# A change to a kernel

A Trainium2 kernel in Tile. Each change is traced through the code before it is run; then its result is given, and at the end why.

## The inputs

From the reference program:

~~~python
kernel_name = 'mk_cond_resid_d1_seqx_r2_c37050'
_drawn_inputs = setup_inputs
def setup_inputs(seed: int=0):
    np.random.seed(seed)
    _w = jnp.asarray
    def _rec_inputs():
        import jax
        import jax.numpy as jnp
        _rk = jax.random.key(seed)
        x = 7.22e-05 + 1 * jax.random.normal(jax.random.fold_in(_rk, 1), (8, 512, 1024), jnp.float32)
        _lenS = 512 - jax.random.randint(jax.random.fold_in(_rk, 7), (8,), 0, max(1, 512 // 4) + 1, jnp.int32)
        _lenS2 = 512 - jax.random.randint(jax.random.fold_in(_rk, 8), (8,), 0, max(1, 512 // 4) + 1, jnp.int32)
        cond_2048 = jax.random.bernoulli(jax.random.fold_in(_rk, 11), 0.5063, (8, 1024)).astype(jnp.float32)
        return (x, cond_2048)
    x, cond_2048 = _rec_inputs()
    def _L0_cond_setup():
        import jax, jax.numpy as jnp
        import numpy as np
        NH = 8
        NEG = -1e+30
        key = jax.random.key(seed)
        k1, k2, k3, k4 = jax.random.split(key, 4)
        B, D, T = (4, 512, 1024)
        x = jax.random.normal(k1, (B, D, T), dtype=jnp.float32)
        mask = jax.random.randint(k2, (B, T), 0, 2).astype(jnp.float32)
        lim = float(np.sqrt(6.0 / (D + D)))
        Wq = jax.random.uniform(k3, (D, D), dtype=jnp.float32, minval=-lim, maxval=lim)
        Wo = jax.random.uniform(k4, (D, D), dtype=jnp.float32, minval=-lim, maxval=lim)
        return {'x': x, 'mask': mask, 'Wq': Wq, 'Wo': Wo}
    _L0_cond_all = _L0_cond_setup()
    _L0_cond_in = {k: v for k, v in _L0_cond_all.items() if k in ('Wq', 'Wo')}
    del _L0_cond_all
    return {'x': x, 'cond_2048': cond_2048, 'L0_cond_Wq': _L0_cond_in['Wq'], 'L0_cond_Wo': _L0_cond_in['Wo']}
def setup_inputs(seed=0):
    import zlib
    import numpy as np
    out = dict(_drawn_inputs(seed))
    spreads = {}
    factors = {}
    for name, (base, spread) in spreads.items():
        noise = np.random.default_rng([zlib.crc32(name.encode()), seed]).standard_normal(out[name].shape)
        drawn = base * np.exp(spread * noise) if base else spread * noise
        out[name] = jnp.asarray(drawn.astype(out[name].dtype))
    for name, factor in factors.items():
        out[name] = (out[name] * factor).astype(out[name].dtype)
    return out
~~~

## The kernel

This version passes the check below. Parts that the changes do not touch are left out, as marked.

~~~python
import math
from collections import defaultdict, deque
from contextlib import ExitStack
import concourse.bass as bass
import concourse.tile as tile
from concourse import mybir
from concourse.masks import make_identity
from concourse._compat import with_exitstack
F32 = mybir.dt.float32
I32 = mybir.dt.int32
AF = mybir.ActivationFunctionType
ALU = mybir.AluOpType
AX = mybir.AxisListType
PSUM = bass.MemoryType.PSUM
DRAM = bass.MemoryType.DRAM
# ... lines 16 to 18 left out
Q = 32
SHORT = 544
LONG = 576
TINY = 1e-26
@with_exitstack
def attention_of_all_tokens(ctx, tc, x, mask, out, ident, wqT, woT):
    nc = tc.nc
    B, D, T = x.shape
    P = 128
    DK = D // NH
    SCALE = 1.0 / math.sqrt(DK)
    ND = D // P
    NT = T // P
    NB = 512
    NN = T // NB
    G = NB // P
    A = P // Q
    sb = ctx.enter_context(tc.tile_pool(name="gsb", bufs=2))
    ps = ctx.enter_context(tc.tile_pool(name="gps", bufs=2, space=PSUM))
    dr = ctx.enter_context(tc.tile_pool(name="gdr", bufs=2, space=DRAM))
    def bank(name):
        return ps.tile([P, NB], F32, tag="t", name=name, bufs=4)
    xs, cqs, ncs, npens = {}, {}, {}, {}
    def load_batch(b):
        xs[b] = []
# ... lines 44 to 64 left out
        nm = f"{b}_{pr}"
# ... lines 66 to 98 left out
    def spread(b, pr, h):
        if (b, pr) not in vds:
            return
        v4 = sb.tile([P, DK, T // Q], F32, tag="v4", name=f"v4_{b}_{pr}_{h}", bufs=2)
        for a in range(A):
            nc.sync.dma_start(
                v4[a * Q : (a + 1) * Q, :, :].rearrange("i (d j) b -> i d (j b)", d=2),
                vds[b, pr][h * DK : (h + 1) * DK, :].rearrange("(d i) n -> i d n", i=Q),
            )
        v4s[b, pr, h] = v4
    es, rs, sums, ris, tes, rbs, cTs, avs = {}, {}, {}, {}, {}, {}, {}, {}
    def scores(u):
        b, pr, h, c = u
        nm = "%d_%d_%d_%d" % u
# ... lines 113 to 136 left out
        b, pr, h, c = u
# ... lines 138 to 140 left out
    def invert(head):
        ris[head] = sb.tile([P, NT], F32, tag="ri", name="ri_%d_%d_%d" % head)
        nc.vector.reciprocal(ris[head], sums.pop(head))
    def shares(head):
        b, pr, h = head
        nm = "%d_%d_%d" % head
        ri = ris.pop(head)
        pt = bank(f"pr_{nm}")
# ... lines 149 to 151 left out
        row = dr.tile([NT, P], F32, tag="row", name=f"row_{nm}")
        nc.sync.dma_start(row, rt)
        if h == 0:
            rbs[b, pr] = sb.tile([P, T], F32, tag="rb", name=f"rb_{nm}", bufs=1)
# ... lines 156 to 159 left out
    def attend(head, part):
        b, pr, h = head
        nm = "%d_%d_%d" % head
# ... lines 163 to 165 left out
        av = avs[head]
# ... lines 167 to 179 left out
        rows = slice(h * DK, (h + 1) * DK)
# ... lines 181 to 186 left out
                sb.tile([P, NB], F32, tag="cT", name=f"cT_{nm}_{n}", bufs=10) for n in range(NN)
# ... lines 188 to 197 left out
        for n in range(NN):
            cols = slice(n * NB, (n + 1) * NB)
# ... lines 200 to 207 left out
    def output(b, ec, n):
        nm = f"{b}_{ec}_{n}"
        cols = slice(n * NB, (n + 1) * NB)
        xr = sb.tile([P, NB], F32, tag="xr", name=f"xr_{nm}")
        nc.sync.dma_start(xr, x[b, ec * P : (ec + 1) * P, cols])
        po = bank(f"po_{nm}")
# ... lines 214 to 228 left out
    with tc.manual_schedule():
# ... lines 230 to 235 left out
        last = None
        for i in range(len(heads) + 1):
            head = heads[i] if i < len(heads) else None
            before = heads[i - 1] if i else None
            if head:
# ... lines 241 to 245 left out
                elif pr == ND - 2 and b + 1 < B:
                    load_batch(b + 1)
                    load_mask(b + 1)
            for s in range(NT // 2):
                for c in (2 * s, 2 * s + 1):
                    if head:
                        scores((*head, c))
                    if last:
                        turn(last)
                        if last[3] == NT - 1:
                            invert(last[:3])
                    last = (*head, c) if head else None
                if s in (1, 2) and before:
                    attend(before, s - 1)
                    if s == 2 and order.index(before[:2]) + 1 < len(order):
                        spread(*order[order.index(before[:2]) + 1], before[2])
# ... lines 262 to 266 left out
                if s == 0 and before:
                    shares(before)
        while outs:
            outs.popleft()()
def attention_of_kept_tokens(ctx, tc, x, mask, wq, wo, out, ident, wqT, woT, verdict, flag):
    nc = tc.nc
    B, D, T = x.shape
    P = 128
    DK = D // NH
    SCALE = 1.0 / math.sqrt(DK)
    ND = D // P
    NT = T // P
    NB = 512
    NN = T // NB
    G = NB // P
    A = P // Q
    NQ = 4
    NC = -(-LONG // P)
    LAST = NC - 1
    LP = LAST * P
    W = NC * P
    assert LP < SHORT < LONG == LP + DK and DK == P // 2
    NK = KH = END = 0
    sizes, places = [], []
    heads = [slice(h * DK, (h + 1) * DK) for h in range(2)]
    def fit_to(n):
        nonlocal NK, KH, END
        NK, KH, END = n, n // 2, n - LP
        assert DK % END == 0
        sizes[:] = [P] * LAST + [END]
        places[:] = [slice(END + c * P, END + (c + 1) * P) for c in range(LAST)] + [slice(0, END)]
    sb = ctx.enter_context(tc.tile_pool(name="fsb", bufs=2))
    ps = ctx.enter_context(tc.tile_pool(name="fps", bufs=2, space=PSUM))
    dr = ctx.enter_context(tc.tile_pool(name="fdr", bufs=2, space=DRAM))
    keep = ctx.enter_context(tc.tile_pool(name="keep", bufs=1))
    quadrant = keep.tile([P, A], F32, name="quadrant")
    within = keep.tile([P, Q], F32, name="within")
    key = keep.tile([P, NC], F32, name="key")
    kept = keep.tile([P, B], F32, name="kept")
    origin = keep.tile([P, B, NT], I32, name="origin")
    placed = keep.tile([P, B, NT], F32, name="placed")
    block_origin = keep.tile([P, NT], I32, name="block_origin")
# ... lines 309 to 315 stand in the diff
    homes = [keep.tile([B * NT, P], F32, name=f"home_{i}") for i in range(2)]
    seen = {}
    ranks = dr.tile([B * NT, P], F32, name="ranks", bufs=1)
    rows_of_x = [dr.tile([T + 1, D], F32, name=f"xd_{b}", bufs=1) for b in range(B)]
    def bank(name, tag="t"):
        return ps.tile([P, NB], F32, tag=tag, name=name, bufs=2)
    weights = {}
    xs, xbars, xmeans, xins, xcs, searches = {}, {}, {}, {}, {}, {}
    stores = [[], []]
    def load_piece(b, r, d, queue=None):
        if r == 0 and d == 0:
            xs[b] = []
        if d == 0:
            xs[b].append(sb.tile([P, ND, NB], F32, tag="x", name=f"x_{b}_{r}", bufs=NN))
        rows = x[b, d * P : (d + 1) * P, r * NB : (r + 1) * NB]
        (queue or nc.sync).dma_start(xs[b][r][:, d, :], rows)
    def turn_first(i):
        n = T // NQ
        if i == 0:
            seen["xt"] = sb.tile([P, D // Q, T // A], F32, tag="whole", name="xt_0", bufs=2)
        xt = seen["xt"].rearrange("p k n -> p (k n)").rearrange("p (k c) -> p k c", c=P)
        xt = xt[:, i * n // Q : (i + 1) * n // Q, :]
        r, at = divmod(i * n, NB)
        nc.vector.transpose(
            xt.rearrange("p k (d f) -> p k d f", d=ND),
            xs[0][r][:, :, at : at + n].rearrange("p d (k t) -> p k d t", t=Q),
        )
        for a in range(A):
            rows = rows_of_x[0][:T, a * P : (a + 1) * P]
            to = rows.rearrange("(a k t) c -> a t k c", a=A, t=Q)[i]
            (nc.sync, nc.gpsimd)[a % 2].dma_start(to, xt[a * Q : (a + 1) * Q, :, :])
    def turn(b, i):
        n = T // NQ
        r, at = divmod(i * n, NB)
        xt = sb.tile([P, n // Q, P], F32, tag="xt", name=f"xt_{b}_{i}", bufs=2)
        nc.vector.transpose(
            xt.rearrange("p k (d f) -> p k d f", d=ND),
            xs[b][r][:, :, at : at + n].rearrange("p d (k t) -> p k d t", t=Q),
        )
        def store():
            for a in range(A):
                rows = rows_of_x[b][:T, a * P : (a + 1) * P]
                if b < B - 1:
                    to = rows.rearrange("(k a t) c -> a t k c", a=A, t=Q)[i]
                else:
                    to = rows.rearrange("(a k t) c -> a t k c", a=A, t=Q)[i]
                nc.sync.dma_start(to, xt[a * Q : (a + 1) * Q, :, :])
        stores[1].append(store)
    def end_rows(b, queue=None):
        (queue or nc.gpsimd).dma_start(rows_of_x[b][T : T + 1, :], seen["zero"])
    def add_features(b, i):
        r, d = divmod(i, ND)
        if i == 0:
            xbars[b] = (sb if b else keep).tile([P, ND, NN], F32, tag=f"xbar_{min(b, 1)}", name=f"xbar_{b}")
        junk = sb.tile([P, NB], F32, tag="junka", name=f"junka_{b}_{i}", bufs=1)
        nc.scalar.activation(junk, xs[b][r][:, d, :], AF.Copy, accum_out=xbars[b][:, d, r : r + 1])
    def mean_of(b):
        total = sb.tile([P, ND], F32, tag="total", name=f"total_{b}")
        nc.vector.tensor_tensor(total, xbars[b][:, :, 0], xbars[b][:, :, 1], ALU.add)
        xmeans[b] = sb.tile([P, ND, A], F32, tag="mean", name=f"mean_{b}")
        nc.vector.tensor_tensor(
            xmeans[b],
            total.unsqueeze(2).to_broadcast([P, ND, A]),
            quadrant.unsqueeze(1).to_broadcast([P, ND, A]),
            ALU.mult,
        )
    def place_ranks(b):
        rank = sb.tile([P, T], F32, tag="rank", name=f"rank_{b}", bufs=1)
# ... lines 384 to 395 left out
    def search(b, i):
        rank, found, source = searches[b]
        junk = sb.tile([P, T], F32, tag="junk", name=f"junk_{b}_{i}", bufs=1)
# ... lines 399 to 404 left out
    def gather(b, i):
# ... lines 406 to 408 left out
        xin = sb.tile([P, D], F32, tag="xin", name=f"xin_{b}_{i}", bufs=NC)
        nc.gpsimd.indirect_dma_start(
            out=xin[:n, :],
            out_offset=None,
            in_=rows_of_x[b],
            in_offset=bass.IndirectOffsetOnAxis(ap=searches[b][2][:n, i : i + 1], axis=0),
        )
        xins[b].append(xin)
    def collect(b, i, tag="t", copy=None):
        n = sizes[i]
        xin = xins[b][i]
        pt = bank(f"xc_{b}_{i}", tag)
# ... lines 421 to 429 left out
        xcs[b] = sb.tile([P, ND, NK + 1], F32, tag="xc", name=f"xc_{b}", bufs=2)
# ... lines 431 to 436 left out
    qTs, qms, vs, tops, biases, shares = {}, {}, {}, {}, {}, {}
    pqs = {}
    def place_queries(pair):
        b, pr = pair
# ... lines 441 to 443 left out
        b, pr = pair
        place_queries(pair)
        for hf in range(2):
# ... lines 447 to 456 left out
    def project(pair, cross):
        b, pr = pair
        if not cross:
            place_queries(pair)
        for d in range(ND):
            for r in range(2):
                rows = slice(r * DK, (r + 1) * DK)
                hf = r ^ cross
                n = KH + hf
                for h in range(2):
                    at = pr * P + h * DK
# ... lines 468 to 478 left out
    def take_queries(pair):
        b, pr = pair
# ... lines 481 to 488 left out
        qms[pair] = sb.tile([P, 1], F32, tag="qm", name=f"qm_{b}_{pr}", bufs=4)
        nc.vector.tensor_copy(qms[pair], hi[:, KH : KH + 1])
    def turn_values(pair):
        nm = "%d_%d" % pair
        qT = qTs[pair]
        v = vs[pair] = sb.tile([P, NC, P], F32, tag="v", name=f"v_{nm}", bufs=2)
        pts = [bank(f"v_{nm}_{h}") for h in range(2)]
        for c in range(NC):
            for r in range(2):
                to = slice(r * DK, (r + 1) * DK)
                at = c * P + r * DK
# ... lines 500 to 517 left out
    def top_of(pair, sq):
        nm = "%d_%d" % pair
        lengths = sb.tile([P, 2 * NC], F32, tag="len", name=f"len_{nm}")
        nc.vector.tensor_reduce(
            lengths,
            sq.rearrange("p c (h d) -> p (c h) d", h=2),
            axis=AX.X,
# ... lines 525 to 528 left out
    def bias_of(pair):
        b, pr = pair
        nm = f"{b}_{pr}"
        pt = bank(f"top_{nm}")
# ... lines 533 to 539 left out
        b, pr = pair
        nm = f"{b}_{pr}"
# ... lines 542 to 545 left out
        shares[pair] = share
    es, rbs, cTs, avs, begun = {}, {}, {}, {}, set()
    reader, gate = [None, None], [None]
    behind = mybir.DependencyInfo(mybir.DependencyClass.Sync, mybir.DependencyReason.DATA)
    def note(read):
        reader[0] = reader[0] or read.ins.name
# ... lines 552 to 554 left out
    def pass_gate(mm):
        if gate[0]:
            tc.add_manual_dep(mm.ins, gate[0], behind, reason="other row tiles' banks")
            gate[0] = None
    def scores(pair, c):
        qT, nm = qTs[pair], "%d_%d_%d" % (*pair, c)
        acc = sums[pair[1] % 2]
        if c < LAST:
            e = sb.tile([P, 2, 2, KH], F32, tag="e", name=f"e_{nm}", bufs=4)
            s = [ps.tile([P, 2, NB], F32, tag="s", name=f"s_{nm}_{h}") for h in range(2)]
            for hf in range(2):
                for h in range(2):
                    for r in range(2):
                        to = slice(r * DK, (r + 1) * DK)
                        at = c * P + r * DK
                        nc.tensor.matmul(
                            s[h][to, hf, :KH],
                            qT[heads[h], at : at + DK],
                            qT[heads[h], hf * KH : (hf + 1) * KH],
# ... lines 574 to 576 left out
            of = [t[:, :, :KH] for t in s]
        else:
            e = sb.tile([P, 2, KH], F32, tag="el", name=f"el_{nm}")
            s = ps.tile([P, 2, NB], F32, tag="s", name=f"s_{nm}")
            for h in range(2):
                for hf in range(2):
                    to = slice(hf * DK, (hf + 1) * DK)
                    nc.tensor.matmul(
                        s[to, h, :KH],
                        qT[heads[h], LP : LP + DK],
                        qT[heads[h], hf * KH : (hf + 1) * KH],
# ... lines 588 to 590 left out
            of = [s[:, h, :KH] for h in range(2)]
        for h in range(2):
            act = nc.scalar.activation(
# ... lines 594 to 598 left out
                accum_out=acc[:, h, c : c + 1],
# ... lines 600 to 603 left out
    def weigh(pair, c, cross):
        v, e = vs[pair], es[pair, c]
        first = (pair, c) not in begun
        begun.add((pair, c))
        if c == 0 and first:
            avs[pair] = [bank("av_%d_%d_%d" % (*pair, hf), "av") for hf in range(2)]
        for r in range(2):
            rows = slice(r * DK, (r + 1) * DK)
            hf = r ^ cross
            for h in range(2):
                mm = nc.tensor.matmul(
                    avs[pair][hf][heads[h], :KH],
                    v[rows, c, heads[h]],
                    e[rows, h, hf, :] if c < LAST else e[rows, h, :],
                    start=(c == 0 and first),
                    stop=(c == LAST),
                )
                pass_gate(mm)
    def weigh_behind(pair, before, c):
        cross = c in (2, 4)
        if c == 0:
            if before:
                weigh(before, LAST - 1, cross)
                weigh(before, LAST, cross)
            return
        if c > 1:
            weigh(pair, c - 2, cross)
        weigh(pair, c - 1, cross)
# ... lines 632 to 669 stand in the diff
        nc.vector.tensor_copy(inv[:, :, LAST], acc[:, :, LAST])
        return inv
    def invert(pair):
        b, pr = pair
        inverses(pair)
        ri = ris[pr % 2]
        rt = sb.tile([P, Q], F32, tag="rt", name=f"rt_{b}_{pr}")
        nc.vector.transpose(rt, ri)
        row = dr.tile([2, NC, A, Q], F32, tag="row", name=f"row_{b}_{pr}")
        for a in range(A):
            nc.sync.dma_start(
                row[:, :, a, :].rearrange("h c j -> (h c) j"), rt[a * Q : a * Q + 2 * NC, :]
            )
        rb = sb.tile([P, W], F32, tag="rb", name=f"rb_{b}_{pr}")
        for h in range(2):
            nc.sync.dma_start(
                rb[h * DK : (h + 1) * DK, :],
# ... lines 687 to 692 stand in the diff
        nc.vector.tensor_tensor(end, end, rb[:, LP + DK : W], ALU.add)
        nc.vector.tensor_tensor(lowest, lowest, end, ALU.min)
        nc.vector.tensor_scalar(end, end, TINY, None, ALU.max)
        nc.vector.reciprocal(end, end)
    def contexts(pair):
        sum_last(pair)
        cT, rb = cTs[pair], rbs.pop(pair)
        nc.vector.tensor_tensor(cT, cT, rb[:, :NK], ALU.mult)
        nc.vector.tensor_copy(cT[:, NK - 1 : NK], qms.pop(pair))
    ods, gs, wholes, pos = {}, {}, {}, {}
    def place_outputs(b):
        if b not in ods:
            ods[b] = dr.tile([NK, D], F32, tag="od", name=f"od_{b}")
        return ods[b]
    def output(b, i, k, of=2):
        n = sizes[i]
        parts = P // n
        w = D // parts
        if k == 0:
            pos[b, i] = sb.tile([P, D], F32, tag="oc", name=f"oc_{b}_{i}", bufs=NC)
        oc = pos[b, i]
        cols = slice(k * w // of, (k + 1) * w // of)
        po = bank(f"po_{b}_{i}_{k}")
        for pr in range(ND):
            for j in range(parts):
                nc.tensor.matmul(
                    po[j * n : (j + 1) * n, cols],
                    cTs[b, pr][:, i * P : i * P + n],
                    woT[:, pr, j * w + cols.start : j * w + cols.stop],
                    start=(pr == 0),
                    stop=(pr == ND - 1),
                )
        note(nc.scalar.copy(oc[:, cols], po[:, cols]))
        if k + 1 < of:
            return
# ... lines 728 to 766 stand in the diff
                nc.vector.tensor_copy(
                    block_origin[a * Q : (a + 1) * Q, j::A],
                    placed[j * Q : (j + 1) * Q, 0, a * (NT // A) : (a + 1) * (NT // A)],
                )
    def in_blocks(t):
        return t.rearrange("(k f) (a n) -> a f k n", f=Q, a=A)
    def load_rows(b, i):
        g = sb.tile([P, D], F32, tag="g", name=f"g_{b}_{i}", bufs=NT)
        if b:
            nc.sync.dma_start(g, rows_of_x[b][i * P : (i + 1) * P, :])
        else:
            rows = rows_of_x[b][:T, :].rearrange("(a n) c -> a n c", a=A)
            for a in range(A):
                nc.sync.dma_start(g[a * Q : (a + 1) * Q, :], rows[a, i * Q : (i + 1) * Q, :])
        gs[b, i] = g
    def finish_blocks(b, i):
        if i == 0:
            wholes[b] = sb.tile([P, D // Q, T // A], F32, tag="whole", name=f"whole_{b}", bufs=2)
        whole = wholes[b]
        nc.vector.transpose(
            whole.rearrange("p (d a) n -> p a d n", a=A)[:, :, :, i * Q : (i + 1) * Q],
            gs.pop((b, i)).rearrange("p (a d f) -> p a d f", a=A, d=ND),
        )
        n = NT if b + 3 < B else G
        if (i + 1) % n == 0:
            cols = slice((i + 1 - n) * Q, (i + 1) * Q)
            def store(a):
                nc.sync.dma_start(
# ... lines 795 to 812 stand in the diff
            out_offset=None,
            in_=ods[b],
            in_offset=bass.IndirectOffsetOnAxis(
# ... lines 816 to 832 stand in the diff
            store()
        stores[1] = stores[0][:n]
        stores[0] = stores[0][n:]
    pairs = [(b, pr) for b in range(B) for pr in range(ND)]
    def load_weights(w, nm, queue=None):
        ws = []
        for e in range(ND):
            t = sb.tile([P, D], F32, tag="g", name=f"{nm}_{e}", bufs=NT)
            (queue or nc.sync).dma_start(t, w[e * P : (e + 1) * P, :])
            ws.append(t)
        return ws
    def turn_keys(d, tag="t"):
        pt = bank(f"wq_t{d}", tag)
        for e in range(ND):
            for k in range(ND):
                at = k * P + d * Q
                nc.tensor.matmul(
                    pt[k * Q : (k + 1) * Q, e * P : (e + 1) * P],
                    weights["wq"][e][:, at : at + Q],
                    ident,
# ... lines 853 to 855 left out
        nc.scalar.copy(wqT[:, d, :], pt)
    def turn_outputs(d):
        pt = bank(f"wo_t{d}")
        for e in range(ND):
            nc.tensor.transpose(
                pt[:, e * P : (e + 1) * P], weights["wo"][e][:, d * P : (d + 1) * P], ident
            )
        nc.scalar.copy(
            woT[:, d, :].rearrange("p (a d f) -> p a d f", a=A, d=ND),
            pt.rearrange("p (d a f) -> p a d f", a=A, d=ND),
        )
    def early():
        BC = B * NT
        mrow = keep.tile([BC, P], F32, name="mrow")
        nc.sync.dma_start(mrow, mask.rearrange("b (c p) -> (b c) p", p=P))
        for r in range(NN):
# ... lines 872 to 874 left out
        seen["zero"] = keep.tile([1, D], F32, name="zero")
        nc.gpsimd.memset(seen["zero"], 0.0)
        end_rows(0, nc.scalar)
        make_identity(nc, ident)
        ones = keep.tile([P, P], F32, name="ones")
        nc.gpsimd.memset(ones, 1.0)
        upto = keep.tile([P, P], F32, name="upto")
        before = keep.tile([BC, B, NT], F32, name="before")
        same = keep.tile([BC, B], F32, name="same")
        def where(t, src, pattern, op, base, mult):
            nc.gpsimd.affine_select(
                t, src, pattern=pattern, compare_op=op, fill=0.0, base=base, channel_multiplier=mult
# ... lines 887 to 890 left out
        nc.gpsimd.tensor_copy(before, same.unsqueeze(2).to_broadcast([BC, B, NT]))
        where(before, before, [[NT, B], [1, NT]], ALU.is_gt, 0, -1)
        nc.gpsimd.iota(
            key, pattern=[[P, NC]], base=0, channel_multiplier=1, allow_small_or_imprecise_dtypes=True
        )
        for ri in ris:
            nc.gpsimd.memset(ri, 1.0)
        nc.vector.tensor_reduce(
            quadrant, ident.rearrange("p (a f) -> p a f", a=A), axis=AX.X, op=ALU.add
# ... lines 900 to 904 left out
        spread = keep.tile([BC, 2, P], F32, name="spread")
# ... lines 906 to 911 left out
        pt = bank("mcol_t")
# ... lines 913 to 915 left out
        pr = bank("rank_t")
# ... lines 917 to 923 left out
        rank = keep.tile([BC, P], F32, name="rank_row")
# ... lines 925 to 929 left out
        for r in range(NN):
            pt = bank(f"rank_{r}")
# ... lines 932 to 952 left out
        for i in range(NC):
            search(0, i)
        for i in range(ND):
            turn_keys(i, ("av", "t")[i % 2])
        for b in range(B):
            nc.vector.tensor_scalar(pads[:, b, :], key, kept[:, b : b + 1], None, ALU.is_ge)
        nc.vector.tensor_scalar(pens, pads, NEG, None, ALU.mult)
        seen.update(totals=totals, spread=spread, mcol=mcol, upto=upto, before=before)
    def load_mixed():
        BC = B * NT
        mids = slice(NT, (B - 1) * NT)
        by_rows = mask.rearrange("b (c p) -> b c p", p=P)
        by_blocks = mask[1 : B - 1].rearrange("b (a c q) -> a b c q", a=A, q=Q)
        mixed = seen["mixed"] = keep.tile([BC, P], F32, tag="mixed", name="mixed")
# ... lines 967 to 970 left out
    def rank_mixed():
        BC = B * NT
        mixed, totals, spread, mcol = (seen[k] for k in ("mixed", "totals", "spread", "mcol"))
        pt = bank("mixed_t")
        nc.tensor.transpose(pt[:, :BC], mixed, ident[:BC, :BC])
        nc.scalar.copy(mcol, pt[:, :BC])
        nc.vector.tensor_reduce(totals[:, 0:1], mixed, axis=AX.X, op=ALU.add)
        nc.vector.tensor_copy(spread[:, 0, :], totals[:, 0:1].to_broadcast([BC, P]))
        pr = bank("rank_mixed_t")
        nc.tensor.matmul(pr[:BC, :P], mcol, seen["upto"], start=True, stop=False)
        nc.tensor.matmul(
            pr[:BC, :P],
            seen["before"].rearrange("p b c -> p (b c)"),
            spread[:, 0, :],
# ... lines 985 to 987 left out
        rank = seen["rank"] = keep.tile([BC, P], F32, tag="mixed_rank", name="mixed_rank")
        note(nc.scalar.copy(rank, pr[:BC, :P]))
        nc.sync.dma_start(ranks, rank)
    def count_blanks():
        for c in range(LAST):
            nc.vector.tensor_scalar(blanks[:, :, c], kept, -1.0, float(NK), ALU.mult, ALU.add)
        nc.vector.tensor_scalar(
            blanks[:DK, :, LAST], kept[:DK, :], -1.0, float(KH), ALU.mult, ALU.add
        )
        nc.vector.tensor_scalar(blanks[:DK, :, LAST], blanks[:DK, :, LAST], 0.0, None, ALU.max)
        nc.vector.tensor_scalar(
            blanks[DK:P, :, LAST], kept[DK:P, :], -1.0, float(NK), ALU.mult, ALU.add
        )
        nc.vector.tensor_scalar(
            blanks[DK:P, :, LAST], blanks[DK:P, :, LAST], float(KH), None, ALU.min
        )
    def place_all():
        BC = B * NT
        mrow, rank = seen["mixed"], seen["rank"]
        home, wrap = homes
        nc.vector.tensor_scalar(home, rank, float(-NK), None, ALU.add)
        nc.vector.tensor_tensor(home, home, mrow, ALU.mult)
        nc.vector.tensor_scalar(home, home, float(NK - 1 + END), None, ALU.add)
        nc.vector.tensor_scalar(wrap, home, float(NK), float(-NK), ALU.is_ge, ALU.mult)
        nc.vector.tensor_tensor(home, home, wrap, ALU.add)
    def turn_places():
        BC = B * NT
        pt = bank("home_t")
# ... lines 1016 to 1021 stand in the diff
        def put(b, pr, c, task, *args, rank=0):
            todo[b, pr, c].append((rank, task, args))
        def squares(pair):
            held[pair] = square(pair)
        def bias_and_share(pair):
            bias_of(pair)
            blank_share(pair)
        for p, (b, pr) in enumerate(pairs[:-1]):
            ahead = pairs[p + 1]
            put(b, pr, 1, project, ahead, 1, rank=5)
            put(b, pr, 2, turn_values, ahead, rank=5)
            put(b, pr, 3, squares, ahead, rank=0)
            put(b, pr, 4, lambda pair: top_of(pair, held.pop(pair)), ahead, rank=0)
            put(b, pr, 4, bias_and_share, ahead, rank=4)
        for n in range(1, B):
# ... lines 1037 to 1043 left out
            else:
                b = n - 2
                if n == 2:
                    loads = [(0, 1, i) for i in range(NC)] + [(0, 2, i) for i in range(3)]
# ... lines 1048 to 1056 left out
                for i in range(NN * A):
                    put(*loads[i], load_piece, n, i // A, i % A)
                put(b, 2, 0, load_ranks, n)
                finds = takes = [(b + 1, 0, i) for i in range(NC)]
# ... lines 1061 to 1064 left out
            for i in range(NN * ND):
                put(*feats[i], add_features, n, i, rank=1)
            for i in range(NC):
# ... lines 1068 to 1072 left out
        for b in range(B - 1):
            nxt = b + 1
            if b < B - 3:
                for i in range(LAST - 1):
                    put(nxt, i + 1, 3, output, b, i, 0, rank=6)
                    put(nxt, i + 1, 4, output, b, i, 1, rank=6)
                put(nxt, 3, 4, output, b, LAST, 0, 1, rank=6.5)
                put(nxt + 1, 0, 3, output, b, LAST - 1, 0, rank=6)
                put(nxt + 1, 0, 4, output, b, LAST - 1, 1, rank=6)
                after = [(nxt + 1, i // NC, i % NC) for i in range(4 * NC)]
                firsts, slots = after[3:], after[6:]
                ends = [(1, 4), (2, 0), (2, 1), (2, 4), (3, 0), (3, 0), (3, 1), (3, 1)]
                ends = [(nxt + 1, *at) for at in ends]
            elif b == B - 3:
# ... lines 1087 to 1089 left out
                put(nxt, 2, 4, output, b, LAST, 0, 1, rank=6.5)
                put(nxt, 3, 3, output, b, 2, 0, 1, rank=6)
                put(nxt, 3, 4, output, b, 3, 0, 1, rank=6)
                firsts = [(nxt, 2 + i // NC, i % NC) for i in range(2, 2 + NT)]
                slots = [(nxt + 1, 0, i // 2) for i in range(NT)]
                ends = [(0, 2), (0, 4), (0, 4), (1, 0), (1, 1), (1, 1), (1, 2), (1, 4)]
                ends = [(nxt + 1, *at) for at in ends]
            else:
                put(nxt, 0, 4, output, b, 0, 0, 1, rank=6)
                put(nxt, 1, 3, output, b, 1, 0, 1, rank=6)
                put(nxt, 1, 4, output, b, 2, 0, 1, rank=6)
                put(nxt, 2, 3, output, b, 3, 0, 1, rank=6)
                put(nxt, 2, 3, output, b, LAST, 0, 1, rank=6.5)
                firsts = [(nxt, 1 + i // NC, i % NC) for i in range(NT)]
                slots = [(nxt, 2, 4)] * 2 + [(nxt, 3, i // 2) for i in range(NT - 2)]
                ends = [(nxt, 3, c) for c in (1, 1, 2, 2, 3, 3)]
            for i in range(NT):
                put(*firsts[i], load_rows, b, i, rank=1)
                put(*slots[i], fetch, b, i, rank=3)
# ... lines 1109 to 1130 stand in the diff
            gather(0, i)
        count_blanks()
        end_rows(1)
        for r in range(NN):
            for d in range(ND):
                load_piece(1, r, d, nc.gpsimd)
        load_mixed()
        put_mean(0)
        for i in range(NC):
            collect(0, i, ("t", "av")[i % 2], (nc.scalar.copy, None)[i % 2])
        weights["wo"] = load_weights(wo, "wo", nc.gpsimd)
        project_first(pairs[0])
        turn_values(pairs[0])
        top_of(pairs[0], square(pairs[0]))
        bias_of(pairs[0])
# ... lines 1146 to 1155 stand in the diff
            final = p + 1 == len(pairs)
            for c in range(NC):
                scores(pair, c)
                open_slot()
                if c == 0 and not final:
                    project(pairs[p + 1], 0)
# ... lines 1162 to 1179 stand in the diff
                    if rank >= 5:
                        task(*args)
                issue_stores(1 + (b == B - 1))
# ... lines 1183 to 1198 stand in the diff
        )
        nc.vector.tensor_reduce(worst[:, 1:2], lowest, axis=AX.X, op=ALU.min)
        nc.vector.tensor_tensor(worst[:, 0:1], worst[:, 0:1], worst[:, 1:2], ALU.min)
        pt = bank("worst_t")
        nc.tensor.transpose(pt[:1, :P], worst[:, 0:1], ident)
        one = sb.tile([1, 1], F32, tag="one", name="one")
# ... lines 1205 to 1213 stand in the diff
    nc = tc.nc
    P, ND, D = weights[0][1].shape
    sb = ctx.enter_context(tc.tile_pool(name="wsb", bufs=2 * ND))
    ps = ctx.enter_context(tc.tile_pool(name="wps", bufs=2, space=PSUM))
    for k, (w, wT) in enumerate(weights):
        rows = []
        for e in range(ND):
            t = sb.tile([P, D], F32, tag="w", name=f"w_{k}_{e}")
            nc.sync.dma_start(t, w[e * P : (e + 1) * P, :])
            rows.append(t)
        for d in range(ND):
            pt = ps.tile([P, D], F32, tag="wt", name=f"wt_{k}_{d}")
            for e in range(ND):
                nc.tensor.transpose(
                    pt[:, e * P : (e + 1) * P], rows[e][:, d * P : (d + 1) * P], ident
                )
            nc.scalar.copy(wT[:, d, :], pt)
@with_exitstack
def kernel_body(
    ctx: ExitStack,
    tc: tile.TileContext,
    x: bass.AP,
    mask: bass.AP,
    wq: bass.AP,
    wo: bass.AP,
    out: bass.AP,
):
    nc = tc.nc
    B, D, T = x.shape
    P = 128
    ND = D // P
    const = ctx.enter_context(tc.tile_pool(name="const", bufs=1))
    ident = const.tile([P, P], F32, name="ident")
    wqT = const.tile([P, ND, D], F32, name="wqT")
    woT = const.tile([P, ND, D], F32, name="woT")
    verdict = const.tile([P, 1], I32, name="verdict")
    flag = const.tile([1, 1], I32, name="flag")
    with ExitStack() as pools:
        early, late = attention_of_kept_tokens(
            pools, tc, x, mask, wq, wo, out, ident, wqT, woT, verdict, flag
# ... lines 1254 to 1256 left out
        fit = nc.values_load(verdict[0:1, 0:1], min_val=0, max_val=2 * T)
        with tc.If(fit < SHORT) as short:
            with tc.manual_schedule():
                late(SHORT)
        with short.Else():
# ... lines 1262 to 1265 left out
    with tc.If(again > 0):
        turn_all_weights(tc, [(wq, wqT), (wo, woT)], ident)
        attention_of_all_tokens(tc, x, mask, out, ident, wqT, woT)
_INS = ['x', 'cond_2048', 'L0_cond_Wq', 'L0_cond_Wo']
_OUTS = [((8, 512, 1024), 'float32')]
def kernel(**inputs):
# ... lines 1272 to 1278 left out
    for name in _INS:
        a = _np.ascontiguousarray(inputs[name])
        arrays[f"in_{name}_dram"] = a
        args.append(nc.dram_tensor(f"in_{name}_dram", a.shape, _mybir.dt.from_np(a.dtype), kind="ExternalInput").ap())
    for i, (shape, dtype) in enumerate(_OUTS):
        dt = _mybir.dt.from_np(_np.dtype(dtype))
        args.append(nc.dram_tensor(f"out_{i}_dram", shape, dt, kind="ExternalOutput").ap())
# ... lines 1286 to 1290 left out
~~~

## The check

Each version is built for the chip and then run in the instruction-level simulator with its race detector on. The run must end, and the outputs must be finite and agree with the reference within bounds. A version can fail by a data race, a semaphore race, a deadlock, NaN or inf, wrong values, a read of memory that it has not written, or a refusal by the build. The simulator fills memory that was never written with NaN and refuses most reads of bytes that still belong to an earlier tile. Tile gives a tile its slot at its first write; tiles of one tag take their slots in the order in which the code first writes them, while other ready work may be reordered; a deadlock over slots is found when the kernel is built.

## Change 1, to the kernel above

~~~diff
--- before.py
+++ after.py
@@ -309,7 +309,7 @@
     pads = keep.tile([P, B, NC], F32, name="pads")
     pens = keep.tile([P, B, NC], F32, name="pens")
     blanks = keep.tile([P, B, NC], F32, name="blanks")
-    low = keep.tile([P, 2, LAST], F32, name="low")
+    low = keep.tile([P, 2, NC], F32, name="low")
     lowest = keep.tile([P, DK], F32, name="lowest")
     sums = [keep.tile([P, 2, NC], F32, name=f"sums_{i}") for i in range(2)]
     ris = [keep.tile([P, Q], F32, name=f"ris_{i}") for i in range(2)]
@@ -632,38 +632,18 @@
     def place_contexts(pair):
         cTs[pair] = sb.tile([P, NK], F32, tag="cT", name="cT_%d_%d" % pair, bufs=2 * ND)
         return cTs[pair]
-    def end_values(pair):
+    def end_values(pair, copies=(nc.scalar.copy, nc.scalar.copy)):
         cT = place_contexts(pair)
         for hf, av in enumerate(avs.pop(pair)):
-            read = nc.scalar.copy(cT[:, hf * KH : (hf + 1) * KH], av[:, :KH])
+            read = copies[hf](cT[:, hf * KH : (hf + 1) * KH], av[:, :KH])
         note(read)
-    def end_values_last(pair):
-        cT = place_contexts(pair)
-        for hf, av in enumerate(avs.pop(pair)):
-            cols = slice(hf * KH, (hf + 1) * KH)
-            nc.vector.tensor_tensor(cT[:, cols], av[:, :KH], rbs[pair][:, cols], ALU.mult)
-        nc.vector.tensor_copy(cT[:, NK - 1 : NK], qms.pop(pair))
-    def spread(pair, inv):
-        rb = rbs[pair] = sb.tile([P, W], F32, tag="rb", name="rb_%d_%d" % pair)
-        for at, n in ((0, LAST), (LAST, 1)):
-            pt = bank("rb_%d_%d" % (pair[1], at))
-            for i in range(n):
-                for h in range(2):
-                    nc.tensor.matmul(
-                        pt[h * DK : (h + 1) * DK, i * P : (i + 1) * P],
-                        inv[:, h, at + i : at + i + 1].to_broadcast([P, DK]),
-                        ident,
-                        start=True,
-                        stop=True,
-                    )
-            nc.scalar.copy(rb[:, at * P : (at + n) * P], pt[:, : n * P])
     def inverses(pair):
         b, pr = pair
         acc, ri = sums[pr % 2], ris[pr % 2]
         nc.vector.tensor_tensor(
             acc, acc, shares.pop(pair).unsqueeze(1).to_broadcast([P, 2, NC]), ALU.add
         )
-        nc.vector.tensor_tensor(low, low, acc[:, :, :LAST], ALU.min)
+        nc.vector.tensor_tensor(low[:, :, :LAST], low[:, :, :LAST], acc[:, :, :LAST], ALU.min)
         nc.vector.tensor_scalar(acc[:, :, :LAST], acc[:, :, :LAST], TINY, None, ALU.max)
         inv = ri[:, : 2 * NC].rearrange("p (h c) -> p h c", h=2)
         nc.vector.reciprocal(inv[:, :, :LAST], acc[:, :, :LAST])
@@ -687,6 +667,32 @@
                 row[h].rearrange("c a j -> (c a j)").partition_broadcast(DK),
             )
         rbs[pair] = rb
+    def invert_tokens(pair):
+        b, pr = pair
+        n = max(Q, END)
+        acc = sums[pr % 2]
+        nc.vector.tensor_tensor(
+            acc, acc, shares.pop(pair).unsqueeze(1).to_broadcast([P, 2, NC]), ALU.add
+        )
+        far = sb.tile([P, 2], F32, tag="far", name=f"far_{b}_{pr}")
+        nc.vector.tensor_copy(far[:n, :], acc[DK : DK + n, :, LAST])
+        nc.vector.tensor_tensor(acc[:n, :, LAST], acc[:n, :, LAST], far[:n, :], ALU.add)
+        nc.vector.tensor_scalar(
+            acc[:n, :, LAST],
+            acc[:n, :, LAST],
+            seen["others"][:n, 0:1],
+            seen["others"][:n, 1:2],
+            ALU.mult,
+            ALU.add,
+        )
+        inv = ris[pr % 2][:, : 2 * NC].rearrange("p (h c) -> p h c", h=2)
+        nc.vector.tensor_scalar(inv, acc, TINY, None, ALU.max)
+        nc.vector.reciprocal(inv, inv)
+        cT = cTs[pair]
+        nc.vector.tensor_copy(cT[:, NK - 1 : NK], qms.pop(pair))
+        nc.vector.tensor_tensor(low[:, :, :LAST], low[:, :, :LAST], acc[:, :, :LAST], ALU.min)
+        nc.vector.tensor_tensor(low[:n, :, LAST], low[:n, :, LAST], acc[:n, :, LAST], ALU.min)
+        invs[pair] = inv.rearrange("p h c -> p c h")
     def sum_last(pair):
         rb = rbs[pair]
         end = rb[:, LP : LP + DK]
@@ -728,39 +734,98 @@
         od = place_outputs(b)
         for j in range(parts):
             nc.gpsimd.dma_start(od[places[i], j * w : (j + 1) * w], oc[j * n : (j + 1) * n, :w])
-    partials = {}
-    def plain(pr):
-        return woT[:, pr, :].rearrange("p (a d f) -> p d a f", a=A, d=ND)
-    def as_plain(t):
-        return t.rearrange("p (d a f) -> p d a f", a=A, d=ND)
+    invs, toks, picked, picks, woP = {}, {}, {}, {}, []
+    def load_homes():
+        row = seen["home_row"]
+        home = seen["home"] = sb.tile([P, T], F32, tag="rank", name="home_spread", bufs=1)
+        nc.sync.dma_start(home, row.rearrange("c p -> (c p)").partition_broadcast(P))
+    def pick(c, r):
+        if (0, 0) not in picks:
+            firsts = sb.tile([P, ND, NK + 1], F32, tag="xc", name="picks", bufs=2)
+            firsts = firsts.rearrange("p d n -> p (d n)")
+            at = 0
+            for k in (0, LAST, *range(1, LAST)):
+                n = NB - (k % LAST) * P
+                picks[k, 0] = firsts[:, at : at + n]
+                at += n
+            for k in range(NC):
+                picks[k, 1] = sb.tile([P, D], F32, tag="xin", name=f"pick_{k}", bufs=NC)
+        at = (c % LAST) * P if r == 0 else 0
+        nc.vector.tensor_scalar(
+            picks[c, r],
+            seen["home"][:, r * NB + at : (r + 1) * NB],
+            seen["slot"][:, c : c + 1],
+            None,
+            ALU.is_equal,
+        )
+    def plain_outputs(pr):
+        w = sb.tile([P, D], F32, tag="oc", name=f"woP_{pr}", bufs=NC)
+        nc.vector.tensor_copy(
+            w.rearrange("p (d a f) -> p d a f", a=A, d=ND),
+            woT[:, pr, :].rearrange("p (a d f) -> p d a f", a=A, d=ND),
+        )
+        woP.append(w)
+    def turn_contexts(pair, tags=("t", "t")):
+        nm = "%d_%d" % pair
+        cT, inv = cTs.pop(pair), invs.pop(pair)
+        tok = toks[pair] = sb.tile([P, W], F32, tag="rb", name=f"tok_{nm}")
+        tok = toks[pair] = tok.rearrange("p (c h d) -> p c h d", c=NC, h=2)
+        pts = [bank(f"tok_{nm}_{i}", tag) for i, tag in enumerate(tags)]
+        for c in range(NC):
+            n = sizes[c]
+            pt = pts[c // LAST][:n, c % LAST * P : (c % LAST + 1) * P]
+            nc.tensor.transpose(pt, cT[:, c * P : c * P + n], ident)
+        nc.vector.tensor_tensor(
+            tok[:, :LAST],
+            pts[0].rearrange("p (c h d) -> p c h d", c=LAST, h=2),
+            inv[:, :LAST].unsqueeze(3).to_broadcast([P, LAST, 2, DK]),
+            ALU.mult,
+        )
+        nc.vector.tensor_tensor(
+            tok[:END, LAST],
+            pts[1][:END, :P].rearrange("p (h d) -> p h d", h=2),
+            inv[:END, LAST].unsqueeze(2).to_broadcast([END, 2, DK]),
+            ALU.mult,
+        )
+    def select(pair, r, tag="t"):
+        nm = "%d_%d" % pair
+        if r == 0:
+            kind = (("xt", 2), ("xt", 2), ("junk", 1), ("rank", 1))[pair[1]]
+            picked[pair[1]] = sb.tile([P, T], F32, tag=kind[0], name=f"picked_{nm}", bufs=kind[1])
+        pt = bank(f"picked_{nm}_{r}", tag)
+        for c in range(NC):
+            n = sizes[c]
+            at = (c % LAST) * P if r == 0 else 0
+            nc.tensor.matmul(
+                pt[:, at:],
+                toks[pair][:n, c].rearrange("p h d -> p (h d)"),
+                picks[c, r][:n, :],
+                start=(c == 0),
+                stop=(c == LAST),
+            )
+        h = NB // 2
+        to = picked[pair[1]][:, r * NB : (r + 1) * NB]
+        note(nc.scalar.copy(to[:, :h], pt[:, :h]))
+        nc.vector.tensor_copy(to[:, h:], pt[:, h:])
+    def add_output(b, r, d, prs, pt):
+        for pr in prs:
+            nc.tensor.matmul(
+                pt,
+                woP[pr][:, d * P : (d + 1) * P],
+                picked[pr][:, r * NB : (r + 1) * NB],
+                start=(pr == prs[0]),
+                stop=(pr == prs[-1]),
+            )
+        xr = xs[b][r][:, d, :]
+        note(nc.vector.tensor_tensor(xr, pt, xr, ALU.add))
     def begin_output(b, i):
-        n = sizes[i]
-        po = bank(f"pa_{b}_{i}")
-        for pr in range(ND - 1):
-            nc.tensor.matmul(
-                as_plain(po[:n, :]),
-                cTs[b, pr][:, i * P : i * P + n],
-                plain(pr),
-                start=(pr == 0),
-                stop=(pr == ND - 2),
-            )
-        pa = sb.tile([P, D], F32, tag="xin", name=f"pa_{b}_{i}", bufs=NC)
-        note(nc.scalar.copy(pa[:n, :], po[:n, :]))
-        partials[i] = pa
-    def end_output(b, i, tag):
-        n = sizes[i]
-        od = place_outputs(b)
-        po = bank(f"po_{b}_{i}", tag)
-        nc.tensor.matmul(
-            as_plain(po[:n, :]),
-            cTs[b, ND - 1][:, i * P : i * P + n],
-            plain(ND - 1),
-            start=True,
-            stop=True,
-        )
-        oc = sb.tile([P, D], F32, tag="oc", name=f"oc_{b}_{i}", bufs=NC)
-        nc.vector.tensor_tensor(oc[:n, :], po[:n, :], partials[i][:n, :], ALU.add)
-        nc.sync.dma_start(od[places[i], :], oc[:n, :])
+        add_output(b, i // ND, i % ND, range(ND - 1), bank(f"part_{i}"))
+    def end_output(b, i, pt):
+        r, d = divmod(i, ND)
+        add_output(b, r, d, [ND - 1], pt)
+        (nc.sync, nc.scalar)[i % 2].dma_start(
+            out[b, d * P : (d + 1) * P, r * NB : (r + 1) * NB], xs[b][r][:, d, :]
+        )
     def place_blocks():
         for a in range(A):
             for j in range(A):
@@ -795,18 +860,6 @@
                     in_blocks(out[b])[a][:, :, cols], whole[a * Q : (a + 1) * Q, :, cols]
                 )
             stores[0].extend(lambda a=a: store(a) for a in range(A))
-    def fetch_last(b):
-        for i in range(NT):
-            tag, bufs = ("xin", NC) if i < NC else ("g", NT)
-            g = sb.tile([P, D], F32, tag=tag, name=f"g_{b}_{i}", bufs=bufs)
-            rows = min(NK, END + (i + 1) * P)
-            nc.gpsimd.indirect_dma_start(
-                out=g,
-                out_offset=None,
-                in_=ods[b][0:rows, :],
-                in_offset=bass.IndirectOffsetOnAxis(ap=origin[:, b, i : i + 1], axis=0),
-            )
-            gs[b, i] = g
     def fetch(b, i):
         nc.gpsimd.indirect_dma_start(
             out=gs[b, i],
@@ -816,17 +869,6 @@
                 ap=origin[:, b, i : i + 1] if b else block_origin[:, i : i + 1], axis=0
             ),
             compute_op=ALU.add,
-        )
-    def finish_tokens(b, i):
-        r, at = divmod(i * P, NB)
-        xr = xs[b][r][:, :, at : at + P]
-        pt = bank(f"o_{b}_{i}", ("t", "av")[i % 2])
-        for d in range(ND):
-            cols = slice(d * P, (d + 1) * P)
-            nc.tensor.transpose(pt[:, cols], gs[b, i][:, cols], ident)
-        nc.vector.tensor_tensor(xr, pt.rearrange("p (d t) -> p d t", d=ND), xr, ALU.add)
-        nc.scalar.dma_start(
-            out[b, :, i * P : (i + 1) * P].rearrange("(d p) t -> p d t", d=ND), xr
         )
     def issue_stores(n=1):
         for store in stores[1]:
@@ -1016,6 +1058,9 @@
         nc.tensor.transpose(pt[:, :BC], homes[0], ident[:BC, :BC])
         nc.vector.tensor_copy(placed, pt[:, :BC].rearrange("p (b c) -> p b c", c=NT))
         nc.vector.tensor_copy(origin, placed)
+    def store_homes():
+        row = seen["home_row"] = dr.tile([NT, P], F32, name="home_row", bufs=1)
+        nc.sync.dma_start(row, homes[0][(B - 1) * NT :, :])
     def plan():
         todo = defaultdict(list)
         held = {}
@@ -1109,22 +1154,45 @@
             for i, at in enumerate(ends):
                 put(*at, finish_blocks, b, i, rank=2 if b + 2 < B else 8)
         last = B - 1
-        for i in range(LAST):
-            put(last, 3, 1 + i, begin_output, last, i, rank=7)
+        for p in range(2):
+            put(last, p + 1, 3, turn_contexts, (last, p), rank=7)
+            for r in range(NN):
+                put(last, p + 1, 4, select, (last, p), r, rank=7)
+        put(last, 3, 1, turn_contexts, (last, 2), rank=7)
+        for r in range(NN):
+            put(last, 3, 2, select, (last, 2), r, rank=7)
+        for i in range(5):
+            put(last, 3, 3 + i // 3, begin_output, last, i, rank=8)
+        for i, at in enumerate(((2, 2), (2, 4), (3, 0), (3, 1))):
+            put(last, *at, plain_outputs, i, rank=3.5)
+        put(last - 1, 2, 0, load_homes, rank=3)
+        for i in range(2 * NC):
+            put(last - 1 + i // 8, 3 * (i < 8), 1 + i // 2 if i < 8 else 1, pick, i % NC, i // NC, rank=3.5)
         for d in range(ND):
             put(0, 3, 3 + d // 2, turn_outputs, d, rank=7)
         put(0, 0, 3, rank_mixed, rank=7)
         put(0, 0, 4, load_ranks, 1)
         put(0, 1, 1, place_all, rank=1)
         put(0, 1, 3, turn_places, rank=7)
+        put(0, 1, 4, store_homes)
+        put(0, 2, 0, number_slots)
         for b in range(2, B):
             put(0, 2, b % NC, end_rows, b, rank=2)
         put(0, 2, 2, place_blocks, rank=0)
         return todo
+    def number_slots():
+        slot = seen["slot"] = sb.tile([P, NC], F32, tag="slot", name="slot")
+        others = seen["others"] = sb.tile([P, 2], F32, tag="others", name="others")
+        nc.gpsimd.iota(
+            slot, pattern=[[P, NC]], base=END, channel_multiplier=1, allow_small_or_imprecise_dtypes=True
+        )
+        nc.gpsimd.tensor_scalar(slot[:, LAST:], slot[:, LAST:], float(-END - LP), None, ALU.add)
+        nc.gpsimd.tensor_scalar(others[:, 1:2], slot[:, LAST:], float(END - 1), None, ALU.is_equal)
+        nc.gpsimd.tensor_scalar(others[:, 0:1], others[:, 1:2], -1.0, 1.0, ALU.mult, ALU.add)
     def late(n):
         fit_to(n)
-        ods.clear()
-        begun.clear()
+        for kept_on in (ods, begun, picks, woP):
+            kept_on.clear()
         reader[:] = None, None
         mean_of(0)
         for i in range(NC):
@@ -1146,10 +1214,8 @@
         blank_share(pairs[0])
         todo = plan()
         settled = defaultdict(list)
-        for p in range(len(pairs) - 2):
-            short = {len(pairs) - 5: (p + 1, 4), len(pairs) - 3: (p + 1, 4)}
-            settled[short.get(p, (p + 2, 1))].append(pairs[p])
-        inv = None
+        for p in range(len(pairs) - ND):
+            settled[(p + 1, 3) if p == len(pairs) - ND - 1 else (p + 2, 1)].append(pairs[p])
         for p, pair in enumerate(pairs):
             b, pr = pair
             before = pairs[p - 1] if p else None
@@ -1162,18 +1228,14 @@
                 weigh_behind(pair, before, c)
                 if c == 0 and before:
                     end_values(before)
-                    if final:
-                        inv = inverses(before)
+                    if before[0] == B - 1:
+                        invert_tokens(before)
                     else:
                         invert(before)
                 tasks = sorted(todo[b, pr, c], key=lambda t: t[0])
                 for rank, task, args in tasks:
                     if rank < 5:
                         task(*args)
-                if final and c == 0:
-                    spread(before, inv)
-                elif final and c == 1:
-                    contexts(before)
                 for earlier in settled[p, c]:
                     contexts(earlier)
                 for rank, task, args in tasks:
@@ -1183,16 +1245,24 @@
         last = pairs[-1]
         open_slot()
         weigh_behind(None, last, 0)
-        spread(last, inverses(last))
-        begin_output(B - 1, LAST)
-        sum_last(last)
-        end_values_last(last)
-        for j, i in enumerate((0, LAST, *range(1, LAST))):
-            end_output(B - 1, i, ("t", "av")[j % 2])
+        end_values(last, (nc.scalar.copy, nc.vector.tensor_copy))
+        invert_tokens(last)
+        begin_output(B - 1, 5)
+        begin_output(B - 1, 6)
+        turn_contexts(last, ("av", "av"))
+        begin_output(B - 1, 7)
         for i in range(NT - 2, NT):
             finish_blocks(B - 2, i)
         while stores[0] or stores[1]:
             issue_stores()
+        for r in range(NN):
+            select(last, r, "av")
+            for d in range(ND):
+                if d % 2:
+                    pt = bank(f"end_{r}_{d}")
+                else:
+                    pt = ps.tile([P, 2, NB], F32, tag="s", name=f"end_{r}_{d}")[:, 0, :]
+                end_output(B - 1, r * ND + d, pt)
         worst = sb.tile([P, 2], F32, tag="worst", name="worst")
         nc.vector.tensor_reduce(
             worst[:, 0:1], low.rearrange("p h c -> p (h c)"), axis=AX.X, op=ALU.min
@@ -1205,9 +1275,6 @@
         nc.vector.tensor_reduce(one, pt[:1, :P], axis=AX.X, op=ALU.min)
         nc.vector.tensor_scalar(one, one, TINY, None, ALU.is_lt)
         nc.vector.tensor_copy(flag, one)
-        fetch_last(B - 1)
-        for i in range(NT):
-            finish_tokens(B - 1, i)
     return early, late
 @with_exitstack
 def turn_all_weights(ctx, tc, weights, ident):
~~~

### Trace

1. Hunks in order.
   - `low` grows to `[P, 2, NC]`.
   - `end_values` takes engines. `end_values_last` and the PE `spread` go, and the `low` update is sliced.
   - `invert_tokens` is new: `sums`, `ris`, tag `far`, `seen["others"]`.
   - `load_homes`, `pick`, `plain_outputs`, `turn_contexts`, `select`, `add_output`, `begin_output` and `end_output` are new or rewritten: tags `rank`, `xc`, `xin`, `oc`, `rb`, `xt`, `junk`, and banks `t`, `av`, `s`.
   - `fetch_last` and `finish_tokens` go.
   - `store_homes` (DRAM `home_row`) and `number_slots` (tags `slot`, `others`) are added, and `plan`, `settled` and the tail are rescheduled.

2. Slot numbers. `slot[p, c] = END + c*P + p`; the LAST column subtracts `END + LP`, leaving p. `place_all` gives a kept token of rank k home `k + END - 1`, less NK when that reaches NK. A dropped token gets `NK - 1 + END - NK = END - 1`. Chunk c below LAST therefore holds homes END+c*P onward, and LAST holds 0..END-1. These agree with `places`.

3. `others`. Column 1 is 1 only at p = END-1, and column 0 is its complement. The LAST sum at that row becomes 1, so the mean column written by `cT[:, NK - 1 : NK]` is divided by 1. `number_slots` runs at (0,2,0), long before batch 7. Closed.

4. `invert_tokens` operands. `far` is copied from partitions 64..64+n to 0..n by a one-input op. The two-input add then starts both inputs at partition 0, so the Vector quadrant rule is not touched. n is 32 or 64. `low[:, :, LAST]` needs an initial value on all partitions; the fill of `low` is in left-out lines, and nothing printed narrows it.

5. Pick storage. Widths are 512 + 512 + 384 + 256 + 128 = 1792 columns. The `xc` tile has 4*545 = 2180 or more. Column offset `(c % LAST) * P` is safe for r = 0: a token with rank in chunk c stands at position c*128 or later, and LAST starts at 0.

6. Do reused tags stay occupied? `rank` was last loaded for batch 7 at (5,2,0) and searched in (6,0,*); `load_homes` is at (6,2,0). `xc` has xc_7 and `picks` live, since xc_6 ends with the projection at (6,2,1). The five `xin` of batch 7 are collected before `project` at (6,3,0), and `pick(.,1)` starts at (6,3,3). The two `xt` slots go to picked 0 and 1, after all turns. All close.

7. `oc` with five slots: order 6_0, 6_1, 6_2, woP_0, 6_3, 6_4, woP_1, woP_2, woP_3. The four weights stay live; the output tiles free theirs after their stores. From a free pool the last one takes the slot of 6_3, since at most four weights are held.

8. `rb` tag: contexts of pair 26 is at (28,1) and of pair 27 at (28,3); the first `tok` is written at (29,3). Each `tok` ends with its `select`. Output of batch 6 first reads (6,3)'s `cT` at (28,4), after contexts at c = 3. Closed.

9. Does `home_row` collide with tag `row`? It has no explicit tag. An untagged tile goes by its name, as the eight tiles of `rows_of_x` do. The writer is `store_homes` at (0,1,4), after `place_all` at (0,1,1). Closed.

10. `turn_contexts`. Transposes give [n,128] into `pts[0]` at c*128, with LAST into `pts[1][:32 or 64, :128]`. Multiplication by `inv` viewed p c h has three free dims, with one PSUM input. Only `tok[:END, LAST]` is written for the end, and `select` reads `[:n]` with n = END. Closed.

11. `select` has ACT read columns 0..255 of a bank while DVE reads 256..511. The Trainium skill's PSUM page says two engines' reads of one bank and quadrant at once collide. Both readers belong to one PSUM tile, and Tile orders same-bank accesses of two engines within a tensor, so they do not overlap. The accumulation starts at c = 0 over all 512 columns and later chunks add within them. Closed.

12. Gate notes. The new noted reads (`select`, `add_output`) read matmuls issued after that slot's `weigh`, so on the in-order PE they still imply the earlier row-tile writes ended. The body of `open_slot` is left out.

13. Feature order of the weights. `turn_outputs` writes `woT[:, d, :]` viewed `"p (a d f) -> p a d f"` from `pt` viewed `"p (d a f) -> p a d f"`. So `woT` columns stand in (a, d, f) order: plain feature d*128 + a*32 + f is at a*128 + d*32 + f. The removed code undid it: `plain` viewed `woT` as `"p (a d f) -> p d a f"` against a destination viewed `"p (d a f) -> p d a f"`. Does `plain_outputs` undo it? It copies
   `w.rearrange("p (d a f) -> p d a f", ...)` from
   `woT[:, pr, :].rearrange("p (a d f) -> p a d f", ...)`.
   With A = 128/32 = 4 and ND = 4 both views are [P,4,4,32], so shapes agree and the build has nothing to refuse. Element (i, j, f) of the destination is column i*128 + j*32 + f; element (i, j, f) of the source is the same column. The copy is the identity.

14. Trial by hand. `woP` column 32 should be plain feature 32 (d=0, a=1, f=0), which stands at `woT` column 128. The copy takes `woT` column 32, which is a=0, d=1, f=0, plain feature 128. Column 0 is right; a middle one, 128, receives feature 32; column 511 (3,3,31) is right. Only blocks with a = d (4 of 16) come out right.

15. Does a consumer compensate? `add_output` takes `woP[pr][:, d * P : (d + 1) * P]` and adds to `xs[b][r][:, d, :]`, which `load_piece` filled from plain rows `d*P..`; `end_output` stores to `out[b, d * P : (d + 1) * P, ...]`. No permutation anywhere. Three quarters of the features in batch 7 get the attention term of another feature.

16. Size. Wq and Wo are uniform within sqrt(6/1024) = 0.077 (spread 0.044), so 512-term projections of unit x have spread near 1. Queries also serve as keys (`qT` on both sides), so a token's score with itself is about 64/8 = 8 and dominates the softmax. The context stays order 1 and so does the output term. Swapped features are wrong by order 1 on both `late` branches, finite.

17. Weighing. Slots, banks and orders followed above close; the fill of `low` and `open_slot` are unseen. The `plain_outputs` copy is certain on every schedule: it builds, runs and yields finite numbers, and batch 7 disagrees with the reference. The forecast is wrong values.

Verdict before the run: it gives wrong values (chance of passing: 4 in 100).

### Result

The version passed the check. It also gave the right result on a Trainium2 chip.

## Why change 1 passed

A near version failed with a data race:

~~~text
PsumBankConflict: PSUM bank conflict (core 0): PE WRITE(av_7_3_0_8769) and the earlier PE WRITE(av_7_3_0_8769) both use PSUM bank 3, partitions 0-31, and nothing orders them: the earlier instruction is PE instruction #4622 and engine PE is only synchronized with PE instructions through #4615. PSUM collision: two Tensor Engine matmuls from different row tiles (stationary operands at SBUF partitions 64 and 0, tiling mode 64x64) write the same PSUM bank quadrant (partitions 0-63 and 0-63) without ordering. The PE array runs different row tiles of one tiling mode concurrently; on trn2 this is NRT error 1004 (PSUM_COLLISION) at 4 or more fp32 columns per matmul and silently wrong sums at 1-2 colu [cut]
~~~

From that version to this one:

~~~diff
--- before.py
+++ after.py
@@ -806,5 +806,5 @@
         h = NB // 2
         to = picked[pair[1]][:, r * NB : (r + 1) * NB]
-        nc.scalar.copy(to[:, :h], pt[:, :h])
+        note(nc.scalar.copy(to[:, :h], pt[:, :h]))
         nc.vector.tensor_copy(to[:, h:], pt[:, h:])
     def add_output(b, r, d, prs, pt):
@@ -818,5 +818,5 @@
             )
         xr = xs[b][r][:, d, :]
-        nc.vector.tensor_tensor(xr, pt, xr, ALU.add)
+        note(nc.vector.tensor_tensor(xr, pt, xr, ALU.add))
     def begin_output(b, i):
         add_output(b, i // ND, i % ND, range(ND - 1), bank(f"part_{i}"))
~~~

The change could break most easily in the final pair's row-tile gate. In `weigh`, `hf = r ^ cross` swaps which row tile writes each `av` bank, and `cross = c in (2, 4)` flips between slots. The Trainium skill's PSUM page says different row tiles may not access one bank at the same time. `pass_gate` gives a matmul a synced dependency on the read that `gate[0]` names.

`plan` puts `project` and `turn_values` only for `pairs[:-1]`, and its last `output` task stands at (7, 2, 3). Among the printed lines, the last pair's slots after c = 0 therefore get noted reads only from `select` and `add_output`. The passing kernel had `note(nc.scalar.copy(pa[:n, :], po[:n, :]))` in the old `begin_output`, which the change removes. Each new noted read waits for matmuls queued after that slot's `weigh`, so waiting for it should also cover those writes. `open_slot`, which arms the gate, is left out.

The near version lacks both `note` calls. Its message names two writes of `av_7_3_0`, stationary operands at partitions 64 and 0, with PE synchronized only through #4615 while the earlier write is #4622. Which flip it was is not stated.

Values hold because `plain_outputs` reads `woT` as `"p (a d f) -> p d a f"`, undoing the order `turn_outputs` stores.

The trace in hindsight. Step 13 went wrong. It gave the source view in `plain_outputs` as `"p (a d f) -> p a d f"` and called the copy the identity. The view that restores plain order is `woT[:, pr, :].rearrange("p (a d f) -> p d a f", a=A, d=ND)`, the same as the removed `plain`. Element (d, a, f) then goes from column a*128 + d*32 + f to d*128 + a*32 + f, so column 32 of `woP` takes `woT` column 128. Step 14's trial and the wrong features of steps 15 to 17 fall with it; the correct result in the simulator and on the chip contradicts them as well.

Step 12 reached the gate and named the right relation, but too briefly. It did not ask which slots of the final pair have any other noted read, although `pairs[:-1]` and the removed `note` in `begin_output` point there; the near version shows that without the two new `note` calls the order is missing.

To carry over. When a change replaces tasks whose PSUM reads were passed to `note`, list for each slot where `weigh` flips row tiles which noted read remains. When it copies a permuted weight, recompute one off-diagonal column from the exact rearrange strings.
